# A change to a kernel

A Trainium2 kernel in raw Bass. Each change is traced through the code before it is run; then its result is given, and at the end why.

## The inputs

The reference program's inputs, by name, type and shape:

~~~text
L0_attn_x: float32 [4, 512, 256]
L0_attn_Wqkv: float32 [256, 768]
L0_attn_bqkv: float32 [768]
L0_attn_Wout: float32 [256, 256]
L0_attn_bout: float32 [256]
L0_ffn_gate_w: float32 [8, 256]
L0_ffn_gate_b: float32 [8]
L0_ffn_w1: float32 [8, 512, 256]
L0_ffn_b1: float32 [8, 512]
L0_ffn_w2: float32 [8, 256, 256]
L0_ffn_b2: float32 [8, 256]
L1_attn_Wq: float32 [256, 256]
L1_attn_bq: float32 [256]
L1_attn_Wk: float32 [128, 256]
L1_attn_bk: float32 [128]
L1_attn_Wv: float32 [128, 256]
L1_attn_bv: float32 [128]
L1_attn_Wo: float32 [256, 256]
L1_attn_bo: float32 [256]
L1_attn_rand_matrix: float32 [8, 16]
L1_ffn_W1: float32 [1024, 256]
L1_ffn_W2: float32 [256, 1024]
L1_ffn_W3: float32 [1024, 256]
~~~

## The kernel

This version passes the check below. Parts that the changes do not touch are left out, as marked.

~~~python
from contextlib import ExitStack
import numpy as np
import concourse.bass as bass
from concourse import mybir
ALU = mybir.AluOpType
ACT = mybir.ActivationFunctionType
F32 = mybir.dt.float32
F32R = mybir.dt.float32r
U32 = mybir.dt.uint32
I32 = mybir.dt.int32
AX_X = mybir.AxisListType.X
P = 128
BATCH, SEQ, D = 4, 512, 256
TOKENS = BATCH * SEQ
TILES = TOKENS // P
BATCH_P = P // BATCH
BT = SEQ // P
KC = D // P
EPS = 1e-5
E, I = 8, 256
# ... lines 21 to 23 left out
H, HD = 16, 16
# ... lines 25 to 27 left out
SK = 64
NB = 2 * -(-((2 * TOKENS + E * (P - 1)) // P) // 2)
PAIRS = NB // 2
REAL = 2 * TOKENS
LO_ROW = 32
ROUND_P = 1.5 * 2.0 ** 23 * P
# ... lines 34 to 39 stand in the diff
    pass
class Semaphores:
# ... lines 42 to 45 left out
    def __call__(self, name):
        self.held.append(self.nc.alloc_semaphore(name=f"{self.tag}_{name}"))
        return self.held[-1]
    def hand_on(self):
        Semaphores.finished.append(self.held)
# ... lines 51 to 53 left out
class Norm:
    def __init__(self, nc, sem, g, tag, slots, rows=None):
        self.nc, self.g, self.slots, self.rows = nc, g, slots, rows
        s = lambda n: sem(f"{tag}_{n}")
        self.stats_done = s("stats_done")
        self.var_done = s("var_done")
# ... lines 60 to 67 left out
    def slot(self, b):
        return b % self.slots if isinstance(b, int) else 0
    def stats(self, dve, b, x_block):
        nc, g, q = self.nc, self.g, self.slot(b)
        for i in range(BT):
# ... lines 73 to 78 stand in the diff
        last.then_inc(self.var_done, 1)
    def stats_of_tile(self, b, i, x_block):
        self.nc.vector.bn_stats(self.g.bn6[:, self.slot(b), i, :], x_block(i)).then_inc(self.stats_done, 1)
    def variance(self, dve, b, stats_done):
        nc, g, q = self.nc, self.g, self.slot(b)
        dve.wait_ge(self.stats_done, stats_done)
        for i in range(BT):
            last = nc.vector.bn_aggr(g.bn2[:, q, i, :], g.bn6[:, q, i, :])
        last.then_inc(self.var_done, 1)
    def normalise_tiles(self, b, tiles, x_block):
        nc, g, q = self.nc, self.g, self.slot(b)
        for i in tiles:
            last = nc.vector.tensor_scalar(self.xn()[:, q, i, :], x_block(i), g.bn2[:, q, i, 0:1],
                                           g.rstd[:, q, i:i + 1], ALU.subtract, ALU.mult)
        return last
    def rstd(self, pool, b):
        nc, g, q = self.nc, self.g, self.slot(b)
        pool.wait_ge(self.var_done, b + 1)
# ... lines 97 to 101 left out
    def normalise(self, dve, b, x_block):
        nc, g, q = self.nc, self.g, self.slot(b)
        dve.wait_ge(self.rstd_done, b + 1)
        if not isinstance(b, int) or b >= self.slots:
            dve.wait_ge(self.turned, b - self.slots + 1)
        for i in range(BT):
            last = nc.vector.tensor_scalar(self.xn()[:, q, i, :], x_block(i), g.bn2[:, q, i, 0:1],
                                           g.rstd[:, q, i:i + 1], ALU.subtract, ALU.mult)
        last.then_inc(self.xn_done, 1)
# ... lines 111 to 124 left out
    def low(self, dve, b, banks, xt_hi, xt_lo):
        dve.wait_ge(self.hi_done, b + 1)
        self.nc.vector.tensor_tensor(xt_lo, self.g.ps[:, banks:banks + KC, :], f32(xt_hi),
                                     ALU.subtract).then_inc(self.lo_done, 1)
class Choice:
    def __init__(self, nc, sem, g, norm, xt_of, across, slots):
        self.nc, self.g, self.norm, self.xt_of, self.across, self.slots = nc, g, norm, xt_of, across, slots
# ... lines 132 to 137 left out
    def gates(self, pe, b, bank):
# ... lines 139 to 142 left out
        hi, lo = self.xt_of(0, b), self.xt_of(1, b)
# ... lines 144 to 182 left out
def program(nc, ins, out):
    with ExitStack() as ctx:
        sb = lambda n, shape, dt=F32: ctx.enter_context(nc.sbuf_tensor(n, shape, dt))
        sem = lambda n: ctx.enter_context(nc.semaphore(n))
# ... lines 187 to 193 left out
        g.bn6 = sb("bn6", [P, BATCH, BT, 6])
        g.bn2 = sb("bn2", [P, BATCH, BT, 2])
# ... lines 196 to 216 left out
        g.low_dram = nc.dram_tensor("low_weights", (E // 2, P, REC_W1 + REC_W2), F32, kind="Internal").ap()
        g.route_dram = nc.dram_tensor("route_rows", (2 * TILES, P), F32, kind="Internal").ap()
        g.xn_dram = nc.dram_tensor("xn_rows", (TOKENS, D), F32, kind="Internal").ap()
        g.made_dram = nc.dram_tensor("made_rows", (REAL + NB * P, D), F32, kind="Internal").ap()
        x_dram = ins["x"].rearrange("b (t p) d -> p (b t) d", p=P)
# ... lines 222 to 227 stand in the diff
            g.wqkv = upper(first, "wqkv", [P, KC, 3 * D])
            g.wout = upper(first, "wout", [P, KC, D])
            experts_stage(nc, g, ins, 0, x_dram, None)
            attention_stage(nc, g, ins)
        g.w1 = upper(ctx, "w1_", [P, KC, HID])
        one = KC * HID * 4
        ahead = lambda n, q, shape: nc.alloc_sbuf_tensor_at(f"{n}{q % 2}", shape, F32R, offset=nc.sbuf_top - (q + 1) * one)
# ... lines 235 to 237 left out
        f.base = nc.sbuf_base
        f.xn = nc.alloc_sbuf_tensor_at("xn", [P, 2, BT, D], F32, offset=f.base)
        f.xt = [nc.alloc_sbuf_tensor_at(f"xt{q}", [P, 2, KC, SEQ], F32R, offset=f.base + (q + 1) * 8192) for q in range(2)]
        f.back = nc.alloc_sbuf_tensor_at("back1", [P, 3, 2, BT, D], F32, offset=f.base + 42 * 1024)
        f.back_here = [sem(f"back1_here{s}") for s in range(3)]
        f.combined, f.w2_low = sem("combined1"), sem("w2_low")
        f.first_norm = Norm(nc, sem, g, "had0_norm", 2, f.xn)
        experts_stage(nc, g, ins, 1, None, f)
        ctx.enter_context(nc.sbuf_tensor("w_space", [P, one], F32, side="right"))
# ... lines 247 to 257 left out
        f.norm = Norm(nc, sem, g, "fea_norm", 2)
# ... lines 259 to 262 left out
        hadamard_stage(nc, g, ins, 1, out, sem("stored"), f)
def by_tiles(rows, b):
    return rows.rearrange("(t p) d -> p t d", p=P)[:, b * BT:(b + 1) * BT, :]
# ... lines 266 to 269 left out
def load_back(sp, g, b):
    for r in range(2):
        sp.dma_start(g.back[:, b, r, :, :], by_tiles(g.made_dram[r * TOKENS:(r + 1) * TOKENS, :], b)) \
            .then_inc(g.back_here[b], 16)
def spin(nc, g, bank, count):
    for _ in range(count):
        nc.tensor.matmul(g.ps[:, bank, 0:P], g.ident[:, :], g.column[:, :], start=True, stop=True)
def x_of(g):
    return lambda b: (lambda i: g.x[:, b * BT + i, :])
class Region:
    def __init__(self, nc, ctx, name, size):
# ... lines 281 to 283 left out
        ctx.enter_context(nc.sbuf_tensor(name, [P, size // 4], F32))
# ... lines 285 to 310 left out
def add_rows(nc, g, f, dve, b, r):
    if r == 0:
        dve.wait_ge(f.back_here[b % 3], 32 * (b // 3 + 1))
    else:
        dve.wait_ge(f.combined, 2 * b + 1)
    for i in range(BT):
        t = b * BT + i
        last = nc.vector.scalar_tensor_tensor(out=g.x[:, t, :], in0=f.back[:, b % 3, r, i, :],
                                              scalar=g.route[:, r, t:t + 1], in1=g.x[:, t, :],
                                              op0=ALU.mult, op1=ALU.add)
    last.then_inc(f.combined, 1)
def experts_stage(nc, g, ins, which, x_dram, f):
    with ExitStack() as ctx:
        tag = f"moe{which}"
# ... lines 325 to 330 stand in the diff
            route_rows = sb("route_rows", [2 * TILES, P])
            route_back = g.route
# ... lines 333 to 381 left out
        later = narrow("later", [P, HID])
        b2_here = sem("b2_here")
# ... lines 384 to 392 stand in the diff
        b1_here, b1_filled = sem("b1_here"), sem("b1_filled")
        hi_split, lo_split, zeroed = sem("hi_split"), sem("lo_split"), sem("zeroed")
# ... lines 395 to 401 left out
        ranked, spread, tokens_ps, index_done, owner_done = (
            sem("ranked"), sem("spread"), sem("tokens_ps"), sem("index_done"), sem("owner_done"))
        b1_turned, b_hi, b_row = sem("b1_turned"), sem("b_hi"), sem("b_row")
# ... lines 405 to 410 left out
            norm = Norm(nc, sem, g, "norm", BATCH)
            choice = Choice(nc, sem, g, norm, lambda q, b: xt[q][:, b % 2, :, :], across, 2)
        split = lambda t, name: [(t[0][:, k, :], t[1][:, k, :], ins[name][:, k, :]) for k in range(KC)]
        flat = lambda ap: ap.rearrange("p a n -> p (a n)")
# ... lines 415 to 425 left out
        h_part = lambda j, half: g.ps[:, 2 * (j % 2):2 * (j % 2) + 2, :].rearrange(
            "p i (c h f) -> p i c h f", c=IC, h=2)[:, :, :, half, :]
# ... lines 428 to 431 left out
        x_block = x_of(g)
        @block.sync
        def _(sp):
            if which == 0:
                for b in range(BATCH):
                    sp.dma_start(g.x[:, b * BT:(b + 1) * BT, :], x_dram[:, b * BT:(b + 1) * BT, :]) \
                        .then_inc(x_here[b], 16)
                    if b == 0:
                        sp.dma_start(g.ident[:, :], ins["ident"]).then_inc(consts, 16)
            def record(e):
# ... lines 442 to 448 stand in the diff
                    sp.dma_start(b2_src[r:r + E, :], ins["b2"]).then_inc(b2_here, 16)
                sp.dma_start(b1_all[:, :, :], ins["moe"].rearrange("e p n -> p e n")[:, :, REC_W1 + REC_W2:REC]) \
                    .then_inc(b1_here, 16)
            if which == 0:
                sp.dma_start(g.gate_w[:, :, :], ins["gate_w"]).then_inc(small_here, 16)
                sp.dma_start(g.gate_b[:, :], ins["gate_b"].rearrange("(a e) -> a e", a=1).partition_broadcast(P)) \
                    .then_inc(small_here, 16)
                sp.dma_start(g.iota[:, :], ins["iota"]).then_inc(small_here, 16)
                biases()
                for e in range(E // 2):
                    record(e)
                for b in range(BATCH):
                    sp.wait_ge(norm.xn_done, b + 1)
# ... lines 462 to 473 stand in the diff
                sp.wait_ge(rows_stored, 16)
                sp.dma_start(route_back[:, :, :], g.route_dram.rearrange("(r t) p -> r (t p)", r=2)
                             .rearrange("r (p a) -> p r a", a=TILES)).then_inc(route_here, 16)
            sp.wait_ge(owner_done, 1)
            for j, (hi, _, source) in enumerate(jobs):
# ... lines 479 to 481 left out
                sp.dma_start(later[:, 0:hi.shape[1]], source).then_inc(later_here, 16)
                if which == 0 and j == len(jobs) - 1:
                    sp.wait_ge(lo_split, E)
                    for e in range(E // 2, E):
                        sp.wait_ge(x_turned, len(jobs) + 4 + 2 * (e - E // 2))
                        sp.dma_start(g.low_dram[e - E // 2], f32(w[1][:, e, :])).then_inc(low_stored, 16)
                if which == 1 and j == 1:
                    for b in range(BATCH):
                        mine = slice(b * BT, (b + 1) * BT)
                        sp.dma_start(g.x[:, mine, :], by_sixteens(g.turned_dram[0])[:, mine, :]).then_inc(x_here[b], 16)
            if which == 1:
                sp.dma_start(w3_raw[:, :, :], ins["w3"]).then_inc(w3_here, 16)
            for s in range(2):
                sp.wait_ge(scattered[s], 16 * PAIRS)
# ... lines 496 to 502 stand in the diff
                for r in range(2):
                    rows = g.made_dram[r * TOKENS:(r + 1) * TOKENS, :]
                    mine = by_sixteens(rows)[:, b * BT:(b + 1) * BT, :]
                    sp.dma_start(f.back[:, b % 3, r, :, :], mine).then_inc(f.back_here[b % 3], 16)
# ... lines 507 to 546 left out
        def _(pe):
            def turn_biases():
                pe.wait_ge(b1_filled, 1)
                for q in range(2 * IC):
                    last = nc.tensor.transpose(Y_BANK[:, q * P:(q + 1) * P], b1_src[:, q, :], g.ident[:, :])
                last.then_inc(b1_turned, 1)
            if which == 0:
# ... lines 554 to 568 left out
                turn_biases()
# ... lines 570 to 573 left out
                .then_inc(ranked, 1)
            spin(nc, g, 4, 13)
# ... lines 576 to 605 stand in the diff
                pe.wait_ge(gathered[j % AHEAD], 32 * (j // AHEAD + 1))
                for i in range(2):
# ... lines 608 to 635 left out
            def second(j):
# ... lines 637 to 640 left out
                for i in range(2):
# ... lines 642 to 644 left out
                    for c in range(IC):
                        weight = lambda q: w[q][:, bass.ds(mine[i], 1), REC_W1 + c * D:REC_W1 + (c + 1) * D]
                        for a, q in ((0, 0), (1, 0), (0, 1)):
                            last = nc.tensor.matmul(O_BANK[:, i * D:(i + 1) * D], yb[a][:, j % 2, i, c, :], weight(q),
                                                    start=False, stop=(c == IC - 1 and q == 1), skip_group_check=True)
# ... lines 650 to 655 stand in the diff
                if 1 <= j < PAIRS - 1:
                    turn(j + 1)
# ... lines 658 to 676 left out
        def _(act):
            def high(e):
                act.wait_ge(rec_here[e], 16)
                raw = w[1 if e < E - LOADED else 0]
                nc.scalar.activation(w[0][:, e, :], f32(raw[:, e, :]), ACT.Copy).then_inc(hi_split, 1)
# ... lines 682 to 685 left out
            def high_biases():
                act.wait_ge(b2_here, 32)
                nc.scalar.activation(b2_hi[:, :], b2_src[:, :], ACT.Copy).then_inc(b_hi, 1)
                act.wait_ge(b1_turned, 1)
                nc.scalar.activation(b1_hi[:, :], Y_BANK, ACT.Copy).then_inc(b_hi, 1)
# ... lines 691 to 694 left out
            if which == 0:
# ... lines 696 to 711 left out
                high_biases()
                routes()
# ... lines 714 to 721 stand in the diff
            def high_x(j):
                act.wait_ge(x_turned, j + 1)
# ... lines 724 to 741 left out
            def high_later(j):
                act.wait_ge(later_here, 16 * (j + 1))
                hi = jobs[j][0]
                nc.scalar.activation(hi, later[:, 0:hi.shape[1]], ACT.Copy).then_inc(later_hi, 1)
# ... lines 746 to 767 left out
        def _(dve):
            def low(b):
                norm.low(dve, b, 4 + 2 * (b % 2), xt[0][:, b % 2, :, :], xt[1][:, b % 2, :, :])
            def stats(b):
                if which == 0:
                    dve.wait_ge(x_here[b], 16)
                norm.stats(dve, b, x_block(b))
            def low_weights(e):
                dve.wait_ge(hi_split, e + 1)
                nc.vector.tensor_tensor(w[1][:, e, :], f32(w[1][:, e, :]), f32(w[0][:, e, :]), ALU.subtract) \
                    .then_inc(lo_split, 1)
            def choose(b):
                choice.choose(dve, b, b % 2)
            def gate_parts():
# ... lines 782 to 787 left out
                nc.vector.tensor_tensor(g.gate_r[:, :, 1, :], g.gate_w[:, :, :], f32(g.gate_r[:, :, 0, :]),
                                        ALU.subtract).then_inc(gate_split, 1)
# ... lines 790 to 812 left out
            def bias_rows():
                dve.wait_ge(b_hi, 2)
                nc.vector.scalar_tensor_tensor(out=b1_row[:, :], in0=f32(b1_hi[:, :]), scalar=g.minus_low[:, :],
                                               in1=Y_BANK, op0=ALU.mult, op1=ALU.add).then_inc(b_row, 1)
                nc.vector.scalar_tensor_tensor(out=b2_row[:, :], in0=f32(b2_hi[:, :]), scalar=g.minus_low[:, :],
                                               in1=b2_src[:, :], op0=ALU.mult, op1=ALU.add).then_inc(b_row, 1)
            if which == 0:
                normalise_and_choose()
            nc.vector.tensor_tensor(margin[:, :], g.top[:, :, 1], g.top[:, :, 0], ALU.subtract).then_inc(margin_done, 1)
# ... lines 822 to 845 left out
            nc.vector.tensor_tensor(flat_of(ahead), flat_of(total), in_tile, ALU.subtract).then_inc(routed, 1)
            dve.wait_ge(routed, 5)
            nc.vector.tensor_scalar(padded, padded, ROUND_P, None, ALU.subtract).then_inc(routed, 1)
# ... lines 849 to 854 left out
            nc.vector.tensor_tensor(starts, ends, padded, ALU.subtract).then_inc(routed, 1)
            dve.wait_ge(routed, 10)
            nc.vector.tensor_tensor(starts, starts, ahead[:, :, 0], ALU.subtract).then_inc(routed, 1)
# ... lines 858 to 872 left out
            nc.vector.tensor_scalar(pos[:, 1, :], pos[:, 1, :], ROUND_P, None, ALU.subtract).then_inc(routed, 1)
            dve.wait_ge(routed, 16)
            nc.vector.tensor_tensor(pos[:, 2, :], pos[:, 0, :], pos[:, 1, :], ALU.subtract)
# ... lines 876 to 883 left out
            for r in range(2):
                mine = slice(r * TILES, (r + 1) * TILES)
# ... lines 886 to 892 stand in the diff
            nc.vector.tensor_scalar(index_f[:, 0, :], slots, float(TOKENS + 1), -float(TOKENS), ALU.is_ge, ALU.mult)
            nc.vector.scalar_tensor_tensor(out=index_f[:, 1, :], in0=slots, scalar=0.0, in1=g.stand_in[:, :],
# ... lines 895 to 913 left out
            nc.vector.tensor_copy(owner_i[:, :], owner[:, :])
            nc.vector.tensor_scalar(owner_row[:, :], owner[:, :], g.row_e[:, :], None, ALU.is_equal) \
# ... lines 916 to 922 stand in the diff
                nc.vector.tensor_tensor(xb[1][:, j % 2, :, :, :].rearrange("p i k s -> p (i k s)"), x_bank(j),
                                        f32(xb[0][:, j % 2, :, :, :]).rearrange("p i k s -> p (i k s)"),
                                        ALU.subtract).then_inc(xlo_done, 1)
# ... lines 926 to 937 left out
            def low_y(j):
                dve.wait_ge(yhi_done, j + 1)
                nc.vector.tensor_tensor(yb[1][:, j % 2, :, :, :].rearrange("p i c s -> p (i c s)"), Y_BANK,
                                        f32(yb[0][:, j % 2, :, :, :]).rearrange("p i c s -> p (i c s)"),
                                        ALU.subtract).then_inc(ylo_done, 1)
            def low_later(j):
                dve.wait_ge(later_hi, j + 1)
                hi, lo, _ = jobs[j]
                nc.vector.tensor_tensor(lo, later[:, 0:hi.shape[1]], f32(hi), ALU.subtract).then_inc(later_lo, 1)
# ... lines 947 to 960 left out
            if which == 1:
# ... lines 962 to 968 left out
                dve.wait_ge(f.combined, 2)
# ... lines 970 to 975 left out
def attention_stage(nc, g, ins):
    with ExitStack() as ctx:
        sb = lambda n, shape, dt=F32: ctx.enter_context(nc.sbuf_tensor(f"att_{n}", shape, dt))
        sem = Semaphores(nc, ctx, "att")
        early = Region(nc, ctx, "att_early", 2 * 3 * D * 4 + BATCH * 2 * BT * D * 4)
        b_src = early("b_src", [P, 3 * D])
        b_hi = early("b_hi", [P, 3 * D], F32R)
        early.again()
        probs = early("probs", [P, 3, 2, 1280])
        summed = early("summed", [P, BT, SEQ])
        turns = Region(nc, ctx, "att_turns", 8192)
        xn = turns("xn", [P, BT, D])
# ... lines 988 to 993 stand in the diff
        bout = sb("bout", [P, D])
# ... lines 995 to 997 left out
        mask = sb("mask", [P, SEQ])
# ... lines 999 to 1006 stand in the diff
        context = sb("context", [P, BT, D])
# ... lines 1008 to 1010 left out
        combined = sem("combined")
# ... lines 1012 to 1015 left out
        q_ps, q_out, k_ps, k_out = sem("q_ps"), sem("q_out"), sem("k_ps"), sem("k_out")
# ... lines 1017 to 1024 left out
        norm = Norm(nc, sem, g, "norm", BATCH)
        after = Norm(nc, sem, g, "after", 2)
# ... lines 1027 to 1033 left out
        PAIR = H // 2
        CARRY = 2
        part = lambda j: sum((BT - a) * P for a in range(j))
        LAST = BATCH - 1
# ... lines 1038 to 1051 left out
        def _(sp):
            row = lambda ap: ap.rearrange("(a n) -> a n", a=1)
            sp.dma_start(rope_c[:, :, :], ins["rope_c"]).then_inc(consts, 16)
            sp.dma_start(rope_s[:, :, :], ins["rope_s"]).then_inc(consts, 16)
            sp.dma_start(mask[:, :], ins["mask"]).then_inc(consts, 16)
            sp.dma_start(bout[:, :], row(ins["bout"]).partition_broadcast(P)).then_inc(consts, 16)
# ... lines 1058 to 1061 left out
            for r in (0, LO_ROW):
                sp.dma_start(b_src[r:r + 1, :], row(ins["bqkv"])).then_inc(consts, 16)
            load_back(sp, g, 1)
            for b in range(2, BATCH):
                sp.wait_ge(g.back_here[b - 2], 32)
                load_back(sp, g, b)
# ... lines 1068 to 1073 left out
            def store_x(b):
                sp.wait_ge(x_added, 2 * b + 2)
                sp.dma_start(by_tiles(g.turned_dram[0], b), g.x[:, b * BT:(b + 1) * BT, :]).then_inc(x_stored, 16)
# ... lines 1077 to 1084 stand in the diff
            sp.wait_ge(x_stored, 16 * BATCH)
            for b in range(BATCH):
                sp.wait_ge(xn_stored[b], 16)
        CONSTS = 16 * 8
        @block.gpsimd
# ... lines 1090 to 1097 stand in the diff
            pool.wait_ge(consts, CONSTS)
            def biased(b):
# ... lines 1100 to 1104 left out
            def swapped(n):
# ... lines 1106 to 1110 left out
                for s in range(2):
                    last = nc.gpsimd.tensor_tensor(
                        dst[:, :, s, :], src[:, :, 1 - s, :],
                        rope_s[:, n % BT, s * HALF:(s + 1) * HALF].unsqueeze(1).to_broadcast([P, 2 * H, HALF]),
                        ALU.mult)
                last.then_inc(b_done, 1)
            def low(n):
                pool.wait_ge(hi_done, n + 1)
# ... lines 1119 to 1126 stand in the diff
                pool.wait_ge(exp_done, 2 * t + 2)
                for j in SHIFTED[step]:
# ... lines 1129 to 1166 left out
        def _(pe):
# ... lines 1168 to 1196 left out
                                            stop=(q == len(STEPS_K) - 1))
                last.then_inc(bv_ps, 1)
# ... lines 1199 to 1205 stand in the diff
            def turn_q(w):
                pe.wait_ge(lo_done, 4 * min(w // PAIR + 1, BATCH))
                if w:
                    pe.wait_ge(k_out, min(w, BATCH * PAIR))
                if w >= CARRY:
                    pe.wait_ge(max_done, 2 * STEPS * (w - CARRY + 1))
                if w > BATCH * PAIR:
                    pe.wait_ge(q_out, w)
                turn_stack(w, q_stack, 4, q_ps)
            def turn_k(w):
                pe.wait_ge(q_out, w + 1)
                turn_stack(w, k_stack, 4, k_ps)
# ... lines 1218 to 1268 left out
            def turn_group(q, bank):
                pe.wait_ge(sum_out, 4 * LAST + q + 1)
# ... lines 1271 to 1274 left out
            def turn_context(b, k, bank):
                pe.wait_ge(context_done, 4 * b + (2 * k + 2 if b == LAST else 4))
# ... lines 1277 to 1289 left out
            def project_last(k, half, bank):
                pe.wait_ge(clo_done, 2 * LAST + k + 1)
# ... lines 1292 to 1308 left out
            pe.wait_ge(g.back_here[0], 32)
# ... lines 1310 to 1325 left out
            for t in range(ALL + LAG + 5):
# ... lines 1327 to 1431 left out
                if t in GROUP_TURNS:
                    q, bank = GROUP_TURNS[t]
                    if bank == 4:
                        pe.wait_ge(q_out, BATCH * PAIR + CARRY)
                        pe.wait_ge(context_done, 4 * LAST + q)
# ... lines 1437 to 1460 left out
            pe.wait_ge(after.var_done, BATCH)
# ... lines 1462 to 1467 left out
        def _(act):
# ... lines 1469 to 1486 left out
            def high(b, i):
                n = 4 * b + i
                act.wait_ge(rot_done, n + 1)
                if b >= 2:
# ... lines 1491 to 1497 stand in the diff
            def out_q(w):
                act.wait_ge(q_ps, w + 1)
# ... lines 1500 to 1502 left out
            def store_x(b):
                act.wait_ge(x_added, 2 * b + 2)
                nc.scalar.dma_start(by_tiles(g.turned_dram[0], b), g.x[:, b * BT:(b + 1) * BT, :]).then_inc(x_stored, 16)
            def store_xn(b):
                act.wait_ge(after.xn_done, b + 1)
                nc.scalar.dma_start(by_tiles(g.xn_dram[:, :], b), g.xn[:, b % 2, :, :]).then_inc(xn_stored[b], 16)
# ... lines 1509 to 1610 left out
        def _(dve):
            tiles = lambda b: (lambda i: g.x[:, b * BT + i, :])
            def normalise(b):
                dve.wait_ge(norm.rstd_done, b + 1)
                if b:
                    dve.wait_ge(xt_ps, 2 * b)
                for i in range(BT):
                    last = nc.vector.tensor_scalar(xn[:, i, :], g.x[:, b * BT + i, :], g.bn2[:, b, i, 0:1],
                                                   g.rstd[:, b, i:i + 1], ALU.subtract, ALU.mult)
                last.then_inc(xn_done, 1)
# ... lines 1621 to 1637 left out
            def out_k(w):
                dve.wait_ge(k_ps, w + 1)
# ... lines 1640 to 1642 left out
            def maxima(t):
                w, step = t // STEPS, t % STEPS
                b, hp = (w + CARRY) // PAIR, (w + CARRY) % PAIR
                for a in range(2):
                    dve.wait_ge(s_ps, 2 * t + a + 1)
                    col = 0
                    for i in SCORES[step]:
# ... lines 1650 to 1656 stand in the diff
                n = 4 * b + i
                dve.wait_ge(sum_turned, n + 1)
# ... lines 1659 to 1663 left out
                nc.vector.tensor_tensor(context[:, i, :].rearrange("p (h d) -> p h d", d=HD), sums[:, :, 0:HD],
                                        inv_sum[:, i, :].unsqueeze(2).to_broadcast([P, H, HD]), ALU.mult) \
                    .then_inc(context_done, 1)
            def normalise_group(q, bank):
                n = 4 * LAST + q
                dve.wait_ge(sum_turned, n + 1)
                if q == 0:
                    dve.wait_ge(ct_ps, 2 * LAST)
# ... lines 1672 to 1682 left out
            def add(b, half, bank):
                dve.wait_ge(x_biased, b + 1)
                dve.wait_ge(out_ps, 2 * b + half + 1)
# ... lines 1686 to 1695 left out
            def after_piece(m, piece):
                if piece < BT:
                    if piece == 0:
                        dve.wait_ge(x_added, 2 * m + 2)
                    after.stats_of_tile(m, piece, tiles(m))
                elif piece == BT:
                    after.variance(dve, m, BT * (m + 1))
                elif piece == BT + 2:
                    dve.wait_ge(after.rstd_done, m + 1)
                    may_overwrite(m)
                    after.normalise_tiles(m, range(0, 2), tiles(m))
                elif piece == BT + 3:
                    after.normalise_tiles(m, range(2, BT), tiles(m)).then_inc(after.xn_done, 1)
            def after_whole(m):
# ... lines 1710 to 1716 stand in the diff
                        dve.wait_ge(combined, 4 * b + 2 * half + 1)
                    for i in range(2 * half, 2 * half + 2):
                        t = b * BT + i
                        last = nc.vector.scalar_tensor_tensor(
                            out=g.x[:, t, :], in0=g.back[:, b, r, i, :], scalar=g.route[:, r, t:t + 1],
                            in1=g.x[:, t, :], op0=ALU.mult, op1=ALU.add)
                    last.then_inc(combined, 1)
            def swapped(n):
# ... lines 1725 to 1729 left out
                for s in range(2):
                    last = nc.vector.tensor_tensor(
                        dst[:, :, s, :], src[:, :, 1 - s, :],
                        rope_s[:, n % BT, s * HALF:(s + 1) * HALF].unsqueeze(1).to_broadcast([P, 2 * H, HALF]),
# ... lines 1734 to 1747 stand in the diff
            dve.wait_ge(bv_hi_done, 1)
            nc.vector.tensor_tensor(ct[1][:, :, 0:P], b_v[:, :].unsqueeze(2).to_broadcast([P, KC, P]),
                                    f32(ct[0][:, :, 0:P]), ALU.subtract).then_inc(bv_lo_done, 1)
# ... lines 1751 to 1759 left out
            dve.wait_ge(combined, 8)
            norm.stats(dve, 1, tiles(1))
            add_back(2, 1)
            out_k(0)
            for t in range(ALL + LAG + 5):
# ... lines 1765 to 1773 left out
                elif t == 6:
                    dve.wait_ge(combined, 4 * BATCH)
# ... lines 1776 to 1837 left out
            for half in range(2):
                add(LAST, half, 2 + half)
                dve.wait_ge(x_added, 2 * LAST + half + 1)
# ... lines 1841 to 1846 left out
            after.normalise_tiles(LAST, range(BT), tiles(LAST)).then_inc(after.xn_done, 1)
            after.low(dve, LAST, bank_of(LAST), xt[0][:, :, :], xt[1][:, :, :])
            choice.choose(dve, LAST, bank_of(LAST) + 1)
def hadamard_stage(nc, g, ins, which, out, stored, f):
    with ExitStack() as ctx:
        tag = f"had{which}"
        sb = lambda n, shape, dt=F32: ctx.enter_context(nc.sbuf_tensor(f"{tag}_{n}", shape, dt))
        sem = Semaphores(nc, ctx, tag)
# ... lines 1855 to 1870 left out
        norm = f.first_norm if which == 0 else f.next_norm
# ... lines 1872 to 1874 left out
        x_block = x_of(g)
# ... lines 1876 to 1880 left out
        def _(sp):
            if which == 0:
                for raw, name in zip(raws, ("lqkv", "lout")):
                    sp.dma_start(raw[:, :, :], ins[name]).then_inc(raw_here, 16)
                sp.dma_start(f.rope[0][:, :, :], ins["rope_c16"]).then_inc(rope_here, 16)
                sp.dma_start(f.rope[1][:, :, :], ins["rope_s16"]).then_inc(rope_here, 16)
# ... lines 1887 to 1891 left out
                for n in range(BLOCKS):
                    to = slice(n * HALF, (n + 1) * HALF)
                    sp.dma_start(f.rand_blocks[n * HD:(n + 1) * HD, 0, to], ins["rand"]).then_inc(blocks_here, 16)
# ... lines 1895 to 1899 left out
            if which == 1:
                rows = out.rearrange("b s d -> (b s) d")
                for m in range(BATCH):
                    sp.wait_ge(x_added, m + 1)
                    tiles = slice(m * BT, (m + 1) * BT)
# ... lines 1905 to 2028 left out
        def _(dve):
# ... lines 2030 to 2061 left out
            for n in range(UNITS):
# ... lines 2063 to 2072 left out
                if c == 1 and b + 1 < BATCH:
                    if which == 0:
                        dve.wait_ge(f.combined, 2 * b + 4)
# ... lines 2076 to 2090 left out
def features_stage(nc, g, ins, f):
# ... lines 2092 to 2101 left out
    with ExitStack() as ctx:
        sb = lambda n, shape, dt=F32: ctx.enter_context(nc.sbuf_tensor(f"fea_{n}", shape, dt))
        sem = Semaphores(nc, ctx, "fea")
# ... lines 2105 to 2133 left out
        norm, next_norm = f.norm, f.next_norm
        x_tile = lambda it: (lambda i: g.x[:, it * BT + i, :])
        x_block = lambda it: g.x[:, it * BT:(it + 1) * BT, :]
# ... lines 2137 to 2155 left out
        def _(pool):
# ... lines 2157 to 2162 left out
            def differences(t):
# ... lines 2164 to 2166 left out
                nc.gpsimd.tensor_tensor(
# ... lines 2168 to 2170 left out
                    ALU.subtract).then_inc(apart_done, 1)
# ... lines 2172 to 2294 left out
        def _(act):
# ... lines 2296 to 2331 left out
            def half_sines(t):
                act.wait_ge(apart_done, t + 1)
                flat = apart[:, t % 3, :, :, :].rearrange("p k h e -> p (k h e)")
                nc.scalar.activation(flat, flat, ACT.Sin, scale=0.5 * TWO_PI).then_inc(sin_done, 1)
            def half_squares(t):
                act.wait_ge(sin_done, t + 1)
                flat = apart[:, t % 3, :, :, :].rearrange("p k h e -> p (k h e)")
                nc.scalar.activation(flat, flat, ACT.Square).then_inc(sin2_done, 1)
            def out_of_psum(t):
                act.wait_ge(ctx_ps, t + 1)
                nc.scalar.activation(context[:, :, t, :],
                                     g.ps[:, 5 + t % 2, 0:D].rearrange("p (h d) -> p h d", d=HD), ACT.Copy,
                                     scale=-2.0 * (H // HKV) / HD).then_inc(ctx_out, 1)
# ... lines 2345 to 2374 left out
        def _(dve):
# ... lines 2376 to 2398 left out
            def wholes(t):
# ... lines 2400 to 2402 left out
                nc.vector.tensor_scalar(whole[:, t % 2, :, :], turns[:, t % 2, :, :], ROUND, ROUND,
                                        ALU.add, ALU.subtract).then_inc(whole_done, 1)
            def rests(t):
# ... lines 2406 to 2408 left out
                nc.vector.tensor_tensor(rest[:, t % 2, :, :], turns[:, t % 2, :, :], whole[:, t % 2, :, :],
                                        ALU.subtract).then_inc(rest_done, 1)
# ... lines 2411 to 2416 left out
            def shift(t):
                dve.wait_ge(summed, t + 1)
                flat = sums[:, t % 2, :, :].rearrange("p k h -> p (k h)")
                nc.vector.tensor_scalar(flat, flat, HALF / 2.0, None, ALU.subtract).then_inc(shifted, 1)
            def weigh(t):
# ... lines 2422 to 2425 left out
                nc.vector.tensor_tensor(
                    wv_prod[:, t % 2, :, :, :],
                    sums[:, t % 2, :, :].unsqueeze(3).to_broadcast([P, HKV, H, HD]),
                    v[:, t % 8, :, :].unsqueeze(2).to_broadcast([P, HKV, H, HD]), ALU.mult).then_inc(prod_done, 1)
# ... lines 2430 to 2461 left out
            for it in range(BATCH):
                dve.wait_ge(ctx_hi, it + 1)
                nc.vector.tensor_tensor(ct[1][:, it % 2, :, :], g.ps[:, 2 * (it % 2):2 * (it % 2) + KC, :],
                                        f32(ct[0][:, it % 2, :, :]), ALU.subtract).then_inc(ctx_lo, 1)
# ... lines 2466 to 2506 left out
def kernel(**inputs):
# ... lines 2508 to 2513 left out
    arrays, ins = {}, {}
    for name, a in laid.items():
        arrays[f"in_{name}"] = _np.ascontiguousarray(a)
        ins[name] = nc.dram_tensor(f"in_{name}", a.shape, _mybir.dt.from_np(a.dtype), kind="ExternalInput").ap()
# ... lines 2518 to 2521 left out
~~~

## The check

Each version is built for the chip and then run in the instruction-level simulator with its race detector on. The run must end, and the outputs must be finite and agree with the reference within bounds. A version can fail by a data race, a semaphore race, a deadlock, NaN or inf, wrong values, a read of memory that it has not written, or a refusal by the build. The simulator fills memory that was never written with NaN and refuses most reads of bytes that still belong to an earlier tile. The race detector takes semaphore waits and drains, with what follows from them, as order. Queue order serves between TensorE's matmuls and transposes, except in the row-tile case below; on another engine it does not order a compute instruction's write after an earlier compute instruction's read, whatever the distance. It also counts as data races, when nothing orders them, two engines on one PSUM bank and 32-partition quadrant, reads included; two matmuls from different row tiles of one tiling mode into one bank and quadrant; and two Pool instructions in which different Q7 cores both read or both write the same 16 partitions, the cores being counted from each operand's start partition. A wait on an engine's compute instruction covers its earlier compute instructions. Most reads of SBUF or PSUM bytes last written under another tensor's name are refused, padding included.

## Change 1, to the kernel above

~~~diff
--- before.py
+++ after.py
@@ -34,6 +34,7 @@
 REC_W1 = KC * 2 * I
 REC_W2 = IC * D
 REC = REC_W1 + REC_W2 + 2 * IC
+EARLY = E // 2 + 1
 def f32(ap):
     return ap.bitcast(F32)
 class Shared:
@@ -73,6 +74,18 @@
             last = nc.vector.bn_stats(g.bn6[:, q, i, :], x_block(i))
         last.then_inc(self.stats_done, 1)
         dve.wait_ge(self.stats_done, 1)
+        dve.wait_ge(self.stats_done, b + 1)
+        for i in range(BT):
+            last = nc.vector.bn_aggr(g.bn2[:, q, i, :], g.bn6[:, q, i, :])
+        last.then_inc(self.var_done, 1)
+    def stats_first(self, b, tiles, x_block):
+        for i in tiles:
+            self.nc.vector.bn_stats(self.g.bn6[:, self.slot(b), i, :], x_block(i))
+    def stats_last(self, dve, b, tiles, x_block):
+        nc, g, q = self.nc, self.g, self.slot(b)
+        for i in tiles:
+            last = nc.vector.bn_stats(g.bn6[:, q, i, :], x_block(i))
+        last.then_inc(self.stats_done, 1)
         dve.wait_ge(self.stats_done, b + 1)
         for i in range(BT):
             last = nc.vector.bn_aggr(g.bn2[:, q, i, :], g.bn6[:, q, i, :])
@@ -222,6 +235,10 @@
         g.route = sb("route", [P, 2, TILES])
         g.back = nc.alloc_sbuf_tensor_at("back", [P, BATCH, 2, BT, D], F32, offset=nc.sbuf_base + 2 * 3 * D * 4)
         g.back_here = [sem(f"back_here{b}") for b in range(BATCH)]
+        g.back_half = sem("back_half")
+        g.w_early = nc.alloc_sbuf_tensor_at("w_early", [P, E, REC_W1 + REC_W2], F32R,
+                                            offset=nc.sbuf_base + E * (REC_W1 + REC_W2) * 4)
+        g.early_here = [sem(f"early_here{e}") for e in range(EARLY)]
         upper = lambda c, n, shape: [c.enter_context(nc.sbuf_tensor(f"{n}{q}", shape, F32R, side="right"))
                                      for q in range(2)]
         with ExitStack() as first:
@@ -325,6 +342,8 @@
         sb = lambda n, shape, dt=F32: ctx.enter_context(nc.sbuf_tensor(f"{tag}_{n}", shape, dt))
         sem = Semaphores(nc, ctx, tag)
         w = [sb(f"w{q}", [P, E, REC_W1 + REC_W2], F32R) for q in range(2)]
+        if which == 1:
+            w[1] = g.w_early
         if which == 0:
             across = sb("across", [2 * E, 2, SEQ])
         else:
@@ -384,9 +403,11 @@
         if which == 0:
             consts, small_here, xn_stored, pool_const = sem("consts"), sem("small_here"), sem("xn_stored"), sem("pool_const")
         x_here = [sem(f"x_here{b}") for b in range(BATCH)]
-        rec_here = [sem(f"rec_here{e}") for e in range(E)]
-        if which == 1:
-            low_here = [sem(f"low_here{e}") for e in range(E)]
+        if which == 0:
+            rec_here = [sem(f"rec_here{e}") for e in range(E)]
+        else:
+            rec_here = g.early_here[0:E // 2] + [sem(f"rec_here{e}") for e in range(E // 2, E)]
+            low_here = g.early_here[E // 2:] + [sem(f"low_here{e}") for e in range(EARLY, E)]
         if which == 0:
             low_stored = sem("low_stored")
         LOADED = E // 2 if which == 1 else 0
@@ -442,7 +463,7 @@
                 to = f32(w[1 if e < E - LOADED else 0][:, e, :])
                 sp.dma_start(to, ins["moe"][e][:, 0:REC_W1 + REC_W2]).then_inc(rec_here[e], 16)
             def stored_low(e):
-                sp.dma_start(f32(w[1][:, e, :]), g.low_dram[e - E // 2]).then_inc(low_here[e], 16)
+                sp.dma_start(f32(w[1][:, e, :]), g.low_dram[e - E // 2]).then_inc(low_here[e - E // 2], 16)
             def biases():
                 sp.wait_ge(zeroed, 1)
                 for r in (0, LO_ROW):
@@ -462,12 +483,10 @@
                     sp.dma_start(by_tiles(g.xn_dram[:, :], b), g.xn[:, b, :, :]).then_inc(xn_stored, 16)
                     record(E // 2 + b)
             else:
-                record(0)
-                record(1)
                 biases()
-                for e in range(2, E):
+                for e in range(E - LOADED, E):
                     record(e)
-                for e in range(E - LOADED, E):
+                for e in range(EARLY, E):
                     stored_low(e)
                 sp.wait_ge(rows_out, 1)
                 sp.dma_start(g.route_dram, route_rows[:, :]).then_inc(rows_stored, 16)
@@ -496,7 +515,11 @@
             if which == 0:
                 sp.wait_ge(low_stored, 16 * (E // 2))
             if which == 0:
-                load_back(sp, g, 0)
+                for half, here in ((0, g.back_half), (1, g.back_here[0])):
+                    tiles = slice(2 * half, 2 * half + 2)
+                    for r in range(2):
+                        sp.dma_start(g.back[:, 0, r, tiles, :],
+                                     by_tiles(g.made_dram[r * TOKENS:(r + 1) * TOKENS, :], 0)[:, tiles, :]).then_inc(here, 16)
             for b in range(BATCH if which == 1 else 0):
                 if b >= 3:
                     sp.wait_ge(f.combined, 2 * (b - 2))
@@ -576,30 +599,21 @@
             pe.wait_ge(routed, 16)
             spin(nc, g, 4, 13)
             for r in range(2):
+                if which == 1 and r == 1:
+                    turn_biases()
                 pe.wait_ge(spread, r + 1)
                 for n in range(r * TILES, (r + 1) * TILES):
                     last = nc.tensor.matmul(g.ps[:, 1, 0:NB], slot_row[:, n, :], slot_token[:, n, :],
                                             start=(n == 0), stop=(n == 2 * TILES - 1))
             last.then_inc(tokens_ps, 1)
             if which == 1:
-                turn_biases()
                 pe.wait_ge(route_done, 2)
                 nc.tensor.transpose(g.ps[0:2 * TILES, 7, 0:P], route[:, :, :].rearrange("p r t -> p (r t)"),
                                     g.ident[:, :]).then_inc(route_turned, 1)
             pe.wait_ge(index_done, 1)
             spin(nc, g, 4, 10)
             pe.wait_ge(owner_done, 1)
-            spin(nc, g, 4, 5 if which == 0 else 13)
-            if which == 1:
-                pe.wait_ge(lo_split, E - LOADED)
-                spin(nc, g, 4, 6)
-            pe.wait_ge(hi_split, E)
-            pe.wait_ge(lo_split, E - LOADED)
-            if which == 1:
-                for e in range(E - LOADED, E):
-                    pe.wait_ge(low_here[e], 16)
-            pe.wait_ge(b_row, 2)
-            pe.wait_ge(owner_done, 1)
+            spin(nc, g, 4, 5)
             def expert(n):
                 return nc.tensor.value_load(owner_i[0:1, n:n + 1], min_val=0, max_val=E - 1)
             def turn(j):
@@ -650,6 +664,16 @@
                 last.then_inc(o_ready, 1)
             turn(0)
             turn(1)
+            if which == 1:
+                pe.wait_ge(b_row, 2)
+                spin(nc, g, 0, 6)
+            pe.wait_ge(hi_split, E)
+            pe.wait_ge(lo_split, E - LOADED)
+            if which == 1:
+                for here in low_here:
+                    pe.wait_ge(here, 16)
+            pe.wait_ge(b_row, 2)
+            pe.wait_ge(owner_done, 1)
             for j in range(PAIRS + 2):
                 if j < PAIRS:
                     first(j)
@@ -714,8 +738,9 @@
             else:
                 routes()
                 for e in range(E):
+                    if e == E - 2:
+                        high_biases()
                     high(e)
-                high_biases()
                 act.wait_ge(route_turned, 1)
                 nc.scalar.activation(route_rows[:, :], g.ps[0:2 * TILES, 7, 0:P], ACT.Copy, scale=0.5) \
                     .then_inc(rows_out, 1)
@@ -886,7 +911,7 @@
                 nc.vector.tensor_tensor(slot_row[:, mine, :], g.column[:, :].unsqueeze(1).to_broadcast([P, TILES, P]),
                                         pos[:, 2, mine].unsqueeze(2).to_broadcast([P, TILES, P]), ALU.is_equal) \
                     .then_inc(spread, 1)
-            for e in (range(5, E) if which == 0 else range(3)):
+            for e in (range(5, E) if which == 0 else range(2)):
                 low_weights(e)
             dve.wait_ge(tokens_ps, 1)
             slots = g.ps[:, 1, 0:NB]
@@ -916,7 +941,7 @@
                 .then_inc(owner_done, 1)
             if which == 1:
                 bias_rows()
-            for e in range(E if which == 0 else 3, E - LOADED):
+            for e in range(E if which == 0 else 2, E - LOADED):
                 low_weights(e)
             def low_x(j):
                 dve.wait_ge(xhi_done, j + 1)
@@ -988,6 +1013,9 @@
         rot = turns("rot", [P, 2, 2 * D])
         turns.again()
         g.xn = turns("after_xn", [P, 2, BT, D])
+        q_stack, k_stack = [], []
+        for stack, name in ((q_stack, "q_stack0"), (k_stack, "k_stack0")):
+            stack.append(sb(name, [P, BT, H, SK], F32R))
         xt = [sb(f"xt{q}", [P, KC, SEQ], F32R) for q in range(2)]
         ct = [sb(f"ct{q}", [P, KC, SEQ], F32R) for q in range(2)]
         b_row = sb("b_row", [P, 3 * D], F32R)
@@ -999,8 +1027,8 @@
         qk = sb("qk", [P, 2, 2 * D])
         part_b = sb("part_b", [P, 2, 2 * D])
         v = sb("v", [P, 2, BT, H, HD + 1])
-        q_stack = sb("q_stack", [P, 2, BT, H, SK], F32R)
-        k_stack = sb("k_stack", [P, 2, BT, H, SK], F32R)
+        for stack, name in ((q_stack, "q_stack1"), (k_stack, "k_stack1")):
+            stack.append(sb(name, [P, BT, H, SK], F32R))
         qt = sb("qt", [P, 4, SEQ], F32R)
         kt = sb("kt", [P, 4, SEQ], F32R)
         inv_sum = sb("inv_sum", [P, BT, H])
@@ -1077,8 +1105,16 @@
             def store_xn(b):
                 sp.wait_ge(after.xn_done, b + 1)
                 sp.dma_start(by_tiles(g.xn_dram[:, :], b), g.xn[:, b % 2, :, :]).then_inc(xn_stored[b], 16)
+            def early(e):
+                if e == 0:
+                    sp.wait_ge(q_ps, LAST * PAIR)
+                    sp.wait_ge(k_ps, LAST * PAIR)
+                source = ins["moe"][e][:, 0:REC_W1 + REC_W2] if e < E // 2 else g.low_dram[e - E // 2]
+                sp.dma_start(f32(g.w_early[:, e, :]), source).then_inc(g.early_here[e], 16)
             for w in range(BATCH * PAIR):
                 place_shift(w)
+                if 0 <= w - LAST * PAIR < EARLY:
+                    early(w - LAST * PAIR)
             for b in range(2, BATCH):
                 store_x(b)
                 store_xn(b)
@@ -1090,8 +1126,8 @@
         def _(pool):
             nc.gpsimd.memset(b_src[:, :], 0.0).then_inc(zeroed, 1)
             for q in range(2):
-                nc.gpsimd.memset(f32(k_stack[:, q, :, :, 3 * HD:SK]), 1.0)
-                nc.gpsimd.memset(f32(q_stack[:, q, :, :, 3 * HD:SK]), 0.0)
+                nc.gpsimd.memset(f32(k_stack[q][:, :, :, 3 * HD:SK]), 1.0)
+                nc.gpsimd.memset(f32(q_stack[q][:, :, :, 3 * HD:SK]), 0.0)
                 last = nc.gpsimd.memset(v[:, q, :, :, HD:HD + 1], 1.0)
             last.then_inc(ready, 1)
             norm.rstd(pool, 0)
@@ -1119,8 +1155,8 @@
                 b, i = n // BT, n % BT
                 halves = rot[:, n % 2, :].rearrange("p (s h d) -> p s h d", s=2, d=HD)
                 for s, (stack, hi, lo) in enumerate(((q_stack, 0, 1), (k_stack, 0, 2))):
-                    last = nc.gpsimd.tensor_tensor(stack[:, b % 2, i, :, lo * HD:(lo + 1) * HD], halves[:, s, :, :],
-                                                   f32(stack[:, b % 2, i, :, hi * HD:(hi + 1) * HD]), ALU.subtract)
+                    last = nc.gpsimd.tensor_tensor(stack[b % 2][:, i, :, lo * HD:(lo + 1) * HD], halves[:, s, :, :],
+                                                   f32(stack[b % 2][:, i, :, hi * HD:(hi + 1) * HD]), ALU.subtract)
                 last.then_inc(lo_done, 1)
             def keep_causal(t):
                 w, step = t // STEPS, t % STEPS
@@ -1199,7 +1235,7 @@
             def turn_stack(w, stack, bank, done):
                 b, hp = w // PAIR, w % PAIR
                 for i in range(BT):
-                    flat = f32(stack[:, b % 2, i, :, :]).rearrange("p h c -> p (h c)")
+                    flat = f32(stack[min(b, LAST) % 2][:, i, :, :]).rearrange("p h c -> p (h c)")
                     last = nc.tensor.transpose(g.ps[:, bank, i * P:(i + 1) * P], flat[:, hp * P:(hp + 1) * P],
                                                g.ident[:, :])
                 last.then_inc(done, 1)
@@ -1491,7 +1527,7 @@
                     act.wait_ge(q_ps, PAIR * (b - 1))
                     act.wait_ge(k_ps, PAIR * (b - 1))
                 halves = rot[:, n % 2, :].rearrange("p (s h d) -> p s h d", s=2, d=HD)
-                cols = lambda stack: stack[:, b % 2, i, :, :].rearrange("p h (c d) -> p h c d", d=HD)
+                cols = lambda stack: stack[b % 2][:, i, :, :].rearrange("p h (c d) -> p h c d", d=HD)
                 twice = lambda s: halves[:, s, :, :].unsqueeze(2).to_broadcast([P, H, 2, HD])
                 nc.scalar.activation(cols(q_stack)[:, :, 0:3:2, :], twice(0), ACT.Copy)
                 nc.scalar.activation(cols(k_stack)[:, :, 0:2, :], twice(1), ACT.Copy).then_inc(hi_done, 1)
@@ -1650,7 +1686,7 @@
                         n = (i + 1) * P
                         last = nc.vector.tensor_tensor_reduce(
                             g.ps[:, a, col:col + n], g.ps[:, a, col:col + n], mask[:, SEQ - n:SEQ],
-                            -1.0, 3.0e38, ALU.add, ALU.min, q_stack[:, b % 2, i, 2 * hp + a, 3 * HD + 1:3 * HD + 2])
+                            -1.0, 3.0e38, ALU.add, ALU.min, q_stack[min(b, LAST) % 2][:, i, 2 * hp + a, 3 * HD + 1:3 * HD + 2])
                         col += n
                     last.then_inc(max_done, 1)
             def normalise_sums(b, i, bank):
@@ -1710,7 +1746,9 @@
                 for piece in range(BT + 4):
                     after_piece(m, piece)
             def add_back(b, half):
-                if half == 0:
+                if b == 0 and half == 0:
+                    dve.wait_ge(g.back_half, 32)
+                elif b == 0 or half == 0:
                     dve.wait_ge(g.back_here[b], 32)
                 for r in range(2):
                     if r:
@@ -1734,14 +1772,16 @@
                         ALU.mult)
                 last.then_inc(b_done, 1)
             add_back(0, 0)
+            dve.wait_ge(combined, 2)
+            norm.stats_first(0, range(0, 2), tiles(0))
             add_back(0, 1)
             dve.wait_ge(combined, 4)
-            norm.stats(dve, 0, tiles(0))
+            norm.stats_last(dve, 0, range(2, BT), tiles(0))
             nc.vector.memset(g.ps[:, 7, :], 0.0).then_inc(cleared, 1)
+            normalise(0)
             dve.wait_ge(b_hi_done, 1)
             nc.vector.scalar_tensor_tensor(out=b_row[:, :], in0=f32(b_hi[:, :]), scalar=g.minus_low[:, :],
                                            in1=b_src[:, :], op0=ALU.mult, op1=ALU.add).then_inc(b_row_done, 1)
-            normalise(0)
             add_back(1, 0)
             low_x(0, 0, 0)
             low_x(0, 1, 1)
~~~

### Trace

**1. Hunks in order.**
- `EARLY = 5`.
- `stats` gains a `b + 1` wait and its own `bn_aggr`; new `stats_first`; the old tail becomes `stats_last`.
- New semaphores `back_half`, `early_here[0..4]`; tensor `w_early` at a fixed offset.
- `which == 1`: `w[1] = g.w_early`.
- `rec_here`, `low_here` rebuilt from `early_here`; `stored_low` index shifted.
- SP of experts 1 drops `record(0..3)` and `stored_low(4)`.
- `load_back(0)` split into halves.
- PE: `turn_biases` earlier; weight waits moved behind `turn(1)`; a `spin` on bank 0.
- ACT: `high_biases` before `high(6)`.
- DVE: `low_weights` split moves from 3 to 2.
- Attention: stacks split into four tensors, slot 0 allocated earlier.
- SP: `early(e)` DMAs into `w_early`.
- Stack index `min(b, LAST) % 2`.
- `add_back` waits; block 0 stats in two parts; `normalise(0)` moved up.

**2. Norm.** `stats` issues the same instructions as before, since the old tail was identical. `stats_last` increments `stats_done` once and `var_done` once, so block 0 counts as before. The wait on the last `bn_stats` covers the two of `stats_first`. `combined >= 2` precedes the reads of tiles 0 and 1; `add_back(0, 0)` brings it to 2.

**3. Address of `w_early`.** With E = I-derived IC = 2: REC_W1 = 2·2·256 = 1024, REC_W2 = 512, one record 6144 bytes, eight records 49152 bytes. `w_early` spans base + 49152 to base + 98304, the place where `w[1]` falls when `w[0]` and `w[1]` are a stage's first allocations. The old `w1` is still allocated, so no later `sb` allocation of experts 1 lands there. Every later use goes through `w[1]`, so names agree: slots 0–3 by `early(0..3)`, slot 4 by `early(4)`, slots 5–7 by `stored_low(5..7)`.

**4. What attention holds there.** `att_early` = 6144 + 32768 = 38912 bytes; `att_turns` 8192, ending at 47104. Each stack is 4·16·64·4 = 16384 bytes: `q_stack0` 47104–63488, `k_stack0` 63488–79872, `xt0` from 79872. Five records end at 49152 + 30720 = 79872. The early DMAs overwrite only slot 0 of the stacks. Record e: 0 and 1 in `q_stack0`, 2 straddles 63488, 3 and 4 in `k_stack0`. Total space is unchanged.

**5. Last reads of slot 0.** PAIR = 8, LAST = 3. Slot 0 serves b = 0 and 2, w = 0–7 and 16–23. `early(0)` waits `q_ps >= 24` and `k_ps >= 24`, which cover turns w = 0..23. Turns at w ≥ 24 use slot 1. `turn_q` waits name `w > BATCH * PAIR` and `q_out >= BATCH * PAIR + CARRY`, so w reaches 32 and 33, b = 4; `min(4, 3) % 2 = 1` moves these off slot 0.

**6. Last writes of slot 0.** Could a write land after `early(0)` starts? `high` and `low` for b = 2: `turn_q(16)` waits `lo_done >= 12`, and `low` waits `hi_done`. `maxima` writes for unit w + CARRY; unit 23 is written by `maxima` of w = 21. `turn_q(23)` waits `max_done >= 2·STEPS·22`, which covers w = 0..21. All are ordered before `q_ps = 24`. `maxima` at w = 30, 31 has b = 4, now slot 1, hp 0 and 1. It conflicts with turns 24 and 25 reading those columns, which precede its `s_ps` wait through PE queue order and `q_out`. `turn_q(32)` waits `max_done >= 2·STEPS·31`, covering w = 30. The body of `place_shift` is left out; nothing printed shows it touching a stack.

**7. Deadlock by SP blocking.** SP waits for `q_ps`, `k_ps >= 24` after `place_shift(24)`. These need turns up to 23, which need work on units ≤ 23 and earlier shifts, already issued. `store_x(2)` follows as before. No cycle shows.

**8. `low_dram` reads.** `early(4)` reads `low_dram[0]`; SP waited `low_stored >= 64` in experts 0, earlier on its own stream. Closed by that wait.

**9. Semaphores.** `rec_here` has 4 + 4 entries; `high(0..3)` waits `early_here[e] >= 16`, one DMA each. `low_here` = `early_here[4]` plus three new ones; `stored_low(5..7)` hits indices 1..3, and PE waits all four. Each has a single increment of 16. `back_half` receives 32 from two DMAs, waited at 32. `back_here[0]` still totals 32 (tiles 2, 3), waited by `add_back(0, 1)`. DVE alone reads `g.back` in printed lines, and for the first half it waits `back_half`. The DMA writes into `g.back` half 0 are ordered before reuse of the region through `combined`.

**10. `turn_biases` inside the bank 1 group.** It writes `Y_BANK`, whose definition is left out. Banks 0–3 belong to `h_part`, and `Y_BANK` is read by `low_y` while h banks are in flight, so it is not bank 1; the Trainium skill, "PSUM — Partial Sum Buffer", states that `first_mm` clears bits only in the output's own bank, so the group survives. It needs `b1_filled`, whose producer is left out; it follows `biases()`, now first on SP. `spin` on bank 4 precedes on the same queue. It now precedes `tokens_ps`; whether DVE still uses that bank for routing then is not printed, but PE has waited `routed >= 16` and `spread >= 1`.

**11. ACT/DVE cycle.** `high_biases` waits `b1_turned`, needing `spread >= 1` from DVE. DVE increments `spread` before `low_weights(0..1)`, which need `hi_split` 1, 2, issued before `high_biases`. `bias_rows` waits `b_hi >= 2`. `low_weights(2..3)` need `hi_split` 3, 4. No cycle. `high(4..7)` run in place on `w[0]`, loaded by `record(4..7)`.

**12. Moved PE waits.** `turn(0)`, `turn(1)` now run before `hi_split`, `lo_split`, `b_row`. They keep `owner_done >= 1` and `gathered`. Question: do they write a bank that ACT (`high_biases`) or DVE (`bias_rows`) still reads? Those read `Y_BANK`; turns write `x_bank(j)`, read by `low_x` alongside `low_y` on `Y_BANK`, so a distinct bank is indicated. For which = 1, ACT reads bank 7 for `route_rows`; the removed waits never covered that read, so its order rests on unchanged lines. `x_bank` is left out. ACT's `high_x(0)` follows `high(7)`, which needs no PE progress beyond `b1_turned`.

**13. `spin` on bank 0.** Written before `first(0)`, same queue; ACT and DVE read h banks only after `first`. Earlier readers of bank 0 on DVE precede `owner_done`. Bank 1 `slots` reads also precede `owner_done`.

**14. `normalise(0)` moved.** It waits `rstd_done >= 1`, from Pool after `var_done`; Pool's `rstd(0)` precedes its `consts` wait and does not need `b_row_done`. It writes `xn`, disjoint from `b_row` and from the bank 7 memset just before it. It reads `bn2`, ordered via `var_done` → `rstd_done`.

**15. Weighing.** No printed line gives a certain fault. The riskiest new access is the `early` DMAs over `q_stack0`/`k_stack0`, closed by `sp.wait_ge(q_ps, LAST * PAIR)`, `sp.wait_ge(k_ps, LAST * PAIR)` and the `min(b, LAST)` index. Remaining risk is a race in the left-out lines at steps 6, 10 and 12. The forecast is a pass.

Verdict before the run: it passes the check (chance of passing: 66 in 100).

### Result

The version passed the check. It also gave the right result on a Trainium2 chip.

## Why change 1 passed

A near version read memory that it had not written, or went out of bounds:

~~~text
RuntimeError: Attempt to read data for sbuf tensor moe1_w1 (id: 129) accessed memory that's potentially conflicting with
  - w_early_50 (line 239, 
~~~

From that version to this one:

~~~diff
--- before.py
+++ after.py
@@ -237,5 +237,5 @@
         g.back_here = [sem(f"back_here{b}") for b in range(BATCH)]
         g.back_half = sem("back_half")
-        g.w_early = nc.alloc_sbuf_tensor_at("w_early", [P, EARLY, REC_W1 + REC_W2], F32,
+        g.w_early = nc.alloc_sbuf_tensor_at("w_early", [P, E, REC_W1 + REC_W2], F32R,
                                             offset=nc.sbuf_base + E * (REC_W1 + REC_W2) * 4)
         g.early_here = [sem(f"early_here{e}") for e in range(EARLY)]
@@ -343,4 +343,6 @@
         sem = Semaphores(nc, ctx, tag)
         w = [sb(f"w{q}", [P, E, REC_W1 + REC_W2], F32R) for q in range(2)]
+        if which == 1:
+            w[1] = g.w_early
         if which == 0:
             across = sb("across", [2 * E, 2, SEQ])
@@ -1109,5 +1111,5 @@
                     sp.wait_ge(k_ps, LAST * PAIR)
                 source = ins["moe"][e][:, 0:REC_W1 + REC_W2] if e < E // 2 else g.low_dram[e - E // 2]
-                sp.dma_start(g.w_early[:, e, :], source).then_inc(g.early_here[e], 16)
+                sp.dma_start(f32(g.w_early[:, e, :]), source).then_inc(g.early_here[e], 16)
             for w in range(BATCH * PAIR):
                 place_shift(w)
~~~

The riskiest place is the hand-over of weights from attention's SP to the second experts stage. `early(e)` writes five records under the name `w_early`. The check refuses most reads of bytes last written under another tensor's name. That rule comes from the check's description, and the near version's message shows it applied.

In the near version `w[1]` was still `moe1_w1`. It lay over the same bytes, from offset 8 × 6144 = 49152. The message names the pair, `moe1_w1` and `w_early_50`, but not the instruction. It is likely `high(0)`, which reads `f32(raw[:, e, :])` with `raw = w[1]` after `rec_here[0]`.

`w[1] = g.w_early` keeps this version right, because writer and readers then share one name. The shape `[P, E, REC_W1 + REC_W2]` makes slots 5 to 7 exist for `stored_low`, which indexes `w[1][:, e, :]` up to 7.

In the kernel before the change, `record` and `stored_low` wrote every slot through `w[1]` itself.

The five records end at 49152 + 30720 = 79872, the end of `k_stack0`. `sp.wait_ge(q_ps, LAST * PAIR)`, the matching `k_ps` wait and `min(b, LAST) % 2` order that overwrite.

The message also shows that both tensors share their bytes, so the near version's refusal is likely one of names only. No chip run of the near version is reported.

The trace in hindsight. Step 3 decided it: "names agree" through `w[1]`, the line the near version lacked. Steps 4 to 6 closed the overwrite, and their byte sums recount.

Step 13's "Bank 1 `slots` reads also precede `owner_done`" is true but beside the point, since the new spin writes bank 0. `pe.wait_ge(owner_done, 1)` does stand before the spin; the later `pe.wait_ge(b_row, 2)`, directly before it, covers DVE work through `bias_rows` as well, and the step omits it. Step 5 misplaces one wait: `pe.wait_ge(q_out, BATCH * PAIR + CARRY)` stands in PE's loop under `GROUP_TURNS`, not in `turn_q`; its conclusion about the slot is unaffected.

Left-out lines or guesses carried step 3 (IC = 2, `w` allocated first), step 6 (`place_shift`), step 10 (`Y_BANK`, `b1_filled`), step 12 (`x_bank`) and step 13 (readers of bank 0). The pass settles that the detector found no race there.

To carry over. When a load is moved into an earlier stage through a tensor at a fixed offset, check that the later stage reads those bytes under the same tensor name and within its shape. Check also that waits cover the last access of whatever occupied those bytes before.
